# A change to a kernel

A Trainium2 kernel in raw Bass. Each change is traced through the code before it is run; then its result is given, and at the end why.

## The inputs

The reference program's inputs, by name, type and shape:

~~~text
x: float32 [3125, 128]
src: int32 [53125]
dst: int32 [53125]
edge_type_8: int32 [53125]
L0_gnn_W1: float32 [8, 128, 128]
L0_gnn_root1: float32 [128, 128]
L0_gnn_b1: float32 [128]
L0_gnn_W2: float32 [8, 128, 128]
L0_gnn_root2: float32 [128, 128]
L0_gnn_b2: float32 [128]
L0_gnn_W3: float32 [8, 128, 128]
L0_gnn_root3: float32 [128, 128]
L0_gnn_b3: float32 [128]
L1_gnn_W1: float32 [128, 128]
L1_gnn_b1: float32 [128]
L1_gnn_W2: float32 [128, 128]
L1_gnn_b2: float32 [128]
L1_gnn_gamma: float32 [128]
L1_gnn_beta: float32 [128]
~~~

## The kernel

This version passes the check below. Parts that the changes do not touch are left out, as marked.

~~~python
from contextlib import ExitStack
import concourse.bass as bass
from concourse import mybir
ALU = mybir.AluOpType
ACT = mybir.ActivationFunctionType
F32 = mybir.dt.float32
BF16 = mybir.dt.bfloat16
I32 = mybir.dt.int32
I16 = mybir.dt.int16
U8 = mybir.dt.uint8
AXIS_X = mybir.AxisListType.X
ds = bass.ds
P = 128
REL = 8
PARTS = 3
LAYERS = 4
GIN = LAYERS - 1
LAST_REL = GIN - 1
LN_EPS = 1e-5
BN_EPS = 1e-5
LAG = 2
# ... lines 22 to 26 left out
EARLY = 32
HALO = 64
SLOTS = 32
BATCH = 8
SELS = 32
CHUNK = 16
STAGES = 3
# ... lines 34 to 36 left out
BANKS = 2
H_BANKS = 3
A_BANKS = 3
REACH = 12
HOTS = 6
# ... lines 42 to 46 left out
WIDE = 512
XR_RING = 8
FILLS = 4
REGS = 16
FORE = 48
FORE_RING = 12
FORE_PACE = 2
# ... lines 54 to 59 stand in the diff
    tiles, blocks = cdiv(edges, P), cdiv(nodes, P)
    per_block = cdiv(edges, nodes)
    assert (blocks - 1) * per_block < tiles <= blocks * per_block
    assert tiles % CHUNK == 0 and edges == per_block * nodes
    assert all(sum(groups) == blocks for groups in SUM_BLOCKS)
    return tiles, blocks, per_block
def gnn_kernel(nc, x, src_t, dst_t, type_t, limits, w_rel, root_w, bias_w,
               gin_w1, gin_b1, gin_w2, gin_b2, gamma, beta, out, tables, recip_rows, EDGES):
    N, D = x.shape
    TILES, BLOCKS, DEG = plan(N, EDGES)
    LAST = BLOCKS - 1
    FULL = LAST * P
    ND_LAST = N - FULL
    NP = BLOCKS * P
    COLS = TILES + 1
    PAD_NODE = N + 5
    CHUNKS = TILES // CHUNK
    CHUNK_KEYS = CHUNK * P
    GROUPS = cdiv(BLOCKS, 4)
    assert REL * (PAD_NODE + 1) < 2 ** 15
    start_of = [P * (t - t % BATCH) // DEG - LEAD + STEP * (t % BATCH) for t in range(TILES)]
    FORE_STEP = start_of[BATCH] - start_of[0]
    fore_start = [FORE_STEP * (t // BATCH) + STEP * (t % BATCH) - FORE_LEAD for t in range(FORE)]
    FORE_SLACK = max(P * t // DEG - FORE_LEAD - s for t, s in enumerate(fore_start))
    assert all(P * t // DEG - FORE_LEAD >= s for t, s in enumerate(fore_start))
    FORE_LOW, FORE_HIGH = -DEG * FORE_LEAD, DEG * (FORE_SPAN - 1 - FORE_LEAD - FORE_SLACK) - (DEG - 1)
    SLACK = max(P * t // DEG - LEAD - start_of[t] for t in range(TILES))
    LOW, HIGH = -DEG * LEAD, DEG * (SPAN - 1 - LEAD - SLACK) - (DEG - 1)
# ... lines 88 to 91 left out
    def pieces(L, t):
        s, found = start_of[t], []
        for k, (b0, b1) in enumerate(span_of[L]):
# ... lines 95 to 102 left out
    assert all(pieces(L, last[L][k])[0][0] == k and len(pieces(L, last[L][k])) == 2
               for L in range(LAYERS) for k in range(SUMS[L] - 1))
    assert TILES % BATCH == 0 and TILES % REGS == 0 and all(last[L][SUMS[L] - 1] == TILES - 1 for L in range(LAYERS))
# ... lines 106 to 110 left out
    FULL_OUT = H_BANKS + A_BANKS
    TAIL_OUT = N - WIDE * FULL_OUT
    assert len(CHUNKS_OUT) == FULL_OUT + 1 and NA % 4 == 0
    dense_at, after = {}, 0
    for b in range(BLOCKS):
        for part in range(PARTS):
# ... lines 117 to 120 left out
    assert FORE % BATCH == 0
    def key_pieces(t):
        s, found = fore_start[t], []
        for j in range(KEY_BANKS):
            lo, hi = max(s, KEY_BANK * j), min(s + FORE_SPAN, KEY_BANK * (j + 1))
            if lo < hi:
                found.append((j, REL * (lo - KEY_BANK * j), REL * (lo - s), REL * (hi - lo)))
        return found
    KEY_BANKS = cdiv(fore_start[FORE - 1] + FORE_SPAN, KEY_BANK)
    key_tiles = [[t for t in range(FORE) if any(p[0] == j for p in key_pieces(t))] for j in range(KEY_BANKS)]
    assert KEY_BANK * KEY_BANKS <= P * SUM_BLOCKS[0][0] and FORE < first[0][1]
    head_order = [("fore", t) for t in range(FORE_RING)]
    for t in range(FORE_RING, FORE, FORE_PACE):
        head_order += [("tile", FORE + (t - FORE_RING) // FORE_PACE)] + [("fore", f) for f in range(t, t + FORE_PACE)]
    HEAD = FORE + (FORE - FORE_RING) // FORE_PACE
    for j in range(0, KEY_BANKS, 2):
        at = head_order.index(("fore", key_tiles[min(j + 1, KEY_BANKS - 1)][-1])) + 3
        head_order.insert(min(at, len(head_order)), ("banks", j))
# ... lines 139 to 144 stand in the diff
        def sb(name, shape, dt=F32):
            return ctx.enter_context(nc.sbuf_tensor(name, shape, dt))
        def sem(name):
            return ctx.enter_context(nc.semaphore(name))
        x_rows = sb("x_rows", [P, BLOCKS, D])
        xT = sb("xT", [P, NP])
        rows = sb("rows", [P, SLOTS, D])
        sel = sb("sel", [P, SELS, SPAN])
        sel_all = sel[:].rearrange("p a k -> p (a k)")
        w_all = sb("w_all", [P, GIN, REL + 1, D])
        w_gin = sb("w_gin", [P, 2, D])
        vecs = sb("vecs", [P, 8])
        stage = sb("stage", [P, STAGES, REL * D])
        iota = sb("iota", [P, EARLY + NP])
        idx = sb("idx", [P, COLS], I32)
        key_f = sb("key_f", [P, COLS])
        norm = sb("norm", [P, COLS])
        code_lo = sb("code_lo", [P, 2 * TILES])
        code, lo_f = code_lo[:, 0:TILES], code_lo[:, TILES:2 * TILES]
        wide = sb("wide", [P, 4 * P])
        ident = wide[:, 0:P]
        zeros = wide[:, P:3 * P].bitcast(BF16)
        ones = sb("ones", [P, P])
        halo = sb("halo", [1, HALO], I16)
        flag = sb("flag", [P, 2], I32)
        small = sb("small", [P, 8])
        ln_stat = sb("ln_stat", [P, BLOCKS, 6])
        ln_mv = sb("ln_mv", [P, BLOCKS, 2])
        ln_sd = sb("ln_sd", [P, BLOCKS])
        ln_rs = sb("ln_rs", [P, BLOCKS])
        ln_nm = sb("ln_nm", [P, BLOCKS])
        bn = sb("bn", [P, max(SUMS), 6])
        agg_s = sb("agg_s", [P, 2, 4 * P])
        hid = sb("hid", [P, 2, 4 * P])
        key_sums = hid
        count = sb("count", [P, 2, BATCH])
        col_i = sb("col_i", [P, 1], I32)
        rest = sb("rest", [P, 4 * P])
        OWN = 448
        early = sb("early", [P, OWN + BLOCKS * NA // 4])
        adjacency = early[:, OWN:OWN + BLOCKS * NA // 4].bitcast(U8).rearrange("p (b d) -> p b d", d=NA)
        clear = early[:, OWN:OWN + BLOCKS * NA // 4]
        dst_f = early[:, OWN - COLS:OWN]
# ... lines 188 to 191 left out
        dst_i = shared(COLS).bitcast(I32)
        src_i = shared(COLS).bitcast(I32)
        type_i = shared(COLS).bitcast(I32)
        tile_at = shared(COLS).bitcast(I32)
        hi_i = shared(COLS).bitcast(I32)
        xr_rows = shared(BLOCKS * D).rearrange("p (b f) -> p b f", f=D)
        iota_i = shared(EARLY + NP).bitcast(I32)
        all_sums = shared(NP)
        fore_rows = shared(FORE * D).rearrange("p (a f) -> p a f", f=D)
        fore_at = rest[:, 0:FORE].bitcast(I32)
        key_near = rest[:, FORE:2 * FORE]
        shift = rest[:, 2 * FORE:2 * FORE + 3 * P]
        assert taken[-1] <= OWN + BLOCKS * NA // 4
        xn0 = xr_rows
        KEYS = REL * FORE_SPAN
        fore_sel = early[:, taken[6]:taken[6] + FORE_RING * KEYS].rearrange("p (a k) -> p a k", k=KEYS)
        assert taken[7] - taken[6] == EARLY + NP and taken[8] - taken[6] >= FORE_RING * KEYS
        y_rows = xr_rows
        scratch = sb("scratch", [P, BLOCKS * PARTS * D // 2])
        chunks = scratch[:, 0:CHUNK_KEYS + 2 * HALO].bitcast(I16).rearrange("p (a k) -> p a k", a=2)
        HOT = BLOCKS * REACH
        hot = scratch[:, 0:HOTS * HOT // 2].bitcast(BF16).rearrange("p (a k) -> p a k", a=HOTS)
        low = scratch[:, HOTS * HOT // 2:HOTS * (HOT + P) // 2].bitcast(BF16).rearrange("p (a k) -> p a k", a=HOTS)
# ... lines 215 to 220 stand in the diff
        SPARE = FULL_OUT * WIDE
        spare = w_all[:].rearrange("p l r o -> p (l r o)").bitcast(BF16)
        in_stage = stage[:].rearrange("p a k -> p (a k)").bitcast(BF16)
        fills = [room[:, SPARE * n:SPARE * n + SPARE] for room in (in_stage, spare) for n in range(2)]
        assert 2 * SPARE <= 2 * D * ((GIN - 1) * (REL + 1) + REL)
# ... lines 226 to 232 stand in the diff
        y_turn = sel_all[:, 0:2 * 512].rearrange("p (a k) -> p a k", k=512)
        found = rows_flat[:, 0:CHUNK_KEYS]
        def bank(name):
            return ctx.enter_context(nc.psum_tensor(name, [P, 512], F32))
        ps_agg = [bank(f"ps_agg{n}") for n in range(BANKS)]
        ps_h = [bank(f"ps_h{n}") for n in range(H_BANKS)]
        ps_a = [bank(f"ps_a{n}") for n in range(A_BANKS)]
        ps_out = ps_h + ps_a + [ps_agg[(SUMS_TO[GIN] - 2) % BANKS]]
        ps_keys, ps_total, ps_base = ps_a[1], ps_a[0], ps_a[2]
        ps_after, ps_far = ps_a[0], ps_a[1]
# ... lines 243 to 272 left out
        s_fill = sem("s_fill")
# ... lines 274 to 291 left out
        s_xturn = sem("s_xturn")
        s_xT = sem("s_xT")
        s_row = [sem(f"s_row{n}") for n in range(SLOTS)]
        s_sel = sem("s_sel")
# ... lines 296 to 301 stand in the diff
        s_key_bank = sem("s_key_bank")
        s_key_used = sem("s_key_used")
        s_mm = sem("s_mm")
        s_sums = sem("s_sums")
# ... lines 306 to 308 left out
        s_evA = sem("s_evA")
        s_evD = sem("s_evD")
        s_stage = [sem(f"s_stage{n}") for n in range(STAGES)]
# ... lines 312 to 336 left out
        def nodes_of(b):
            return P if b < LAST else ND_LAST
        def wait_sums(eng, L, k, fast):
            if fast and k == SUMS[L] - 1:
                eng.wait_ge(s_mm, (TILES * (L + 1) - FORE) // BATCH)
# ... lines 342 to 345 left out
        def wait_bank(eng, L, k):
# ... lines 347 to 349 left out
            elif SUMS_TO[LAST_REL] <= earlier < SUMS_TO[GIN]:
# ... lines 351 to 353 left out
        def sums_of(L, k):
            return ps_agg[(SUMS_TO[L] + k) % BANKS][:, 0:P * SUM_BLOCKS[L][k]]
# ... lines 356 to 359 left out
        def table_of(L, b):
            return BLOCKS * L + b
        def block_of(b):
            return slice(P * b, P * b + P)
        def turn_x(pe, g):
# ... lines 365 to 368 left out
            for b in range(b0, b1):
                mm = nc.tensor.transpose(ps_agg[g % 2][:, P * (b - b0):P * (b - b0) + P], xn0[:, b, :], ident[:])
            mm.then_inc(s_xturn, 1)
        def transform(pe, L, b, half):
            if half == 0:
# ... lines 374 to 376 left out
                elif b == span_of[L - 1][sums_with[L - 1][b]][0]:
                    if b == 0 and L == 1:
                        pe.wait_ge(s_wr, 16 * (GIN - 1))
                    pe.wait_ge(s_close, SUMS_TO[L - 1] + sums_with[L - 1][b] + 1)
            earlier = 2 * table_of(L, b) + half - H_BANKS
            if earlier >= 0:
                pe.wait_ge((s_evA, s_evD)[earlier % 2], earlier // 2 + 1)
# ... lines 384 to 386 left out
        def open_sums(pe, L, k):
            wait_bank(pe, L, k)
            psum = sums_of(L, k)
            if L < GIN:
                nc.tensor.matmul(psum, w_all[:, L, REL, :], xT[:, nodes_in(L, k)], start=True, stop=False)
# ... lines 392 to 398 left out
        def sum_tile(pe, L, t):
            G = TILES * L + t
            if G % BATCH == 0:
                pe.wait_ge(s_sel, (G - FORE) // BATCH + 1)
            pe.wait_ge(s_row[G % SLOTS], 16 * ((G - FORE) // SLOTS + 1))
            for k, at, in_window, width in pieces(L, t):
                if t == first[L][k]:
                    open_sums(pe, L, k)
                mm = nc.tensor.matmul(sums_of(L, k)[:, at:at + width], rows[:, G % SLOTS, :],
                                      sel[:, G % SELS, in_window:in_window + width], start=False,
                                      stop=(t == last[L][k]))
                if t == last[L][k] and k < SUMS[L] - 1:
                    mm.then_inc(s_sums, 1)
            if t % BATCH == BATCH - 1:
                mm.then_inc(s_mm, 1)
        def fore_tile(pe, t):
            for j, at, in_window, width in key_pieces(t):
                if t == key_tiles[j][0]:
                    if j >= A_BANKS:
                        pe.wait_ge(s_key_bank, j - A_BANKS + 1)
                    nc.tensor.matmul(ps_a[j % A_BANKS][:], zeros[:, 0:P], zeros[:], start=True, stop=False)
            pe.wait_ge(s_fore_sel, t + 1)
            pe.wait_ge(s_fore_row[t // BATCH], 16 * BATCH)
            for j, at, in_window, width in key_pieces(t):
                mm = nc.tensor.matmul(ps_a[j % A_BANKS][:, at:at + width], fore_rows[:, t, :],
                                      fore_sel[:, t % FORE_RING, in_window:in_window + width], start=False,
                                      stop=(t == key_tiles[j][-1]))
            mm.then_inc(s_fore, 1)
        def key_banks(pe, j):
            banks = min(2, KEY_BANKS - j)
            pe.wait_ge(s_key_bank, j + banks)
            by_relation = key_sums[:, 0:banks, :].rearrange("p a (n r) -> p (a n) r", r=REL)
            for r in range(REL):
# ... lines 432 to 437 stand in the diff
                mm = nc.tensor.transpose(sums_of(LAST_REL, k)[:, P * n:P * n + P], hid[:, k % 2, P * n:P * n + P], ident[:])
            mm.then_inc(s_hturn, 1)
        def pairs(pe, a):
            pe.wait_ge(s_low, a + 1)
# ... lines 442 to 444 left out
            nc.tensor.matmul(ps_a[a % A_BANKS][:, 0:HOT], low[:, a % HOTS, :], hot[:, a % HOTS, :],
# ... lines 446 to 453 left out
        def dense(pe, b, part):
            wait_dense(pe, b, part)
            if b == 0 and part == 0:
                pe.wait_ge(s_evA, BLOCKS * GIN)
                pe.wait_ge(s_evD, BLOCKS * GIN)
                pe.wait_ge(s_add, TILES)
            for q in range(FULL_OUT):
                mm = nc.tensor.matmul(ps_out[q][:], xp[:, b, part, :], fill_of(b)[:, WIDE * q:WIDE * q + WIDE],
                                      start=(b == 0 and part == 0), stop=False)
            if part == PARTS - 1:
                mm.then_inc(s_dense, 1)
        def dense_tail(pe, b):
# ... lines 466 to 469 left out
            for part in range(PARTS):
                mm = nc.tensor.matmul(ps_out[FULL_OUT][:, 0:TAIL_OUT], xp[:, b, part, :], fill_tail[:, b, :],
                                      start=(b == 0 and part == 0), stop=(b == LAST and part == PARTS - 1))
            if b == LAST:
                mm.then_inc(s_out, 1)
        def dense_last(pe, q):
            for part in range(PARTS):
                if q == 0:
                    wait_dense(pe, LAST, part)
                mm = nc.tensor.matmul(ps_out[q][:], xp[:, LAST, part, :], fill_of(LAST)[:, WIDE * q:WIDE * q + WIDE],
                                      start=False, stop=(part == PARTS - 1))
            mm.then_inc(s_out, 1)
# ... lines 482 to 491 left out
        def gin_first(pe, k):
            pe.wait_ge(s_close, SUMS_TO[GIN] + k + 1)
# ... lines 494 to 509 left out
        def scalar_xT(act, g):
            b0, b1 = x_groups[g]
            act.wait_ge(s_xturn, g + 1)
            nc.scalar.copy(xT[:, P * b0:P * b1], ps_agg[g % 2][:, 0:P * (b1 - b0)]).then_inc(s_xT, 1)
        def scalar_norm(act, g):
            b0, b1 = x_groups[g]
            act.wait_ge(s_nm0, g + 1)
            for b in range(b0, b1):
                done = nc.scalar.activation(xn0[:, b, :], x_rows[:, b, :], ACT.Relu, bias=ln_nm[:, b:b + 1],
                                            scale=ln_rs[:, b:b + 1])
            done.then_inc(s_xn, 1)
        def key_whole(act, j):
# ... lines 522 to 524 left out
            nc.scalar.copy(key_sums[:, j % 2, :], ps_a[j % A_BANKS][:]).then_inc(s_key_bank, 1)
        def evacuate(eng, copy, L, b, half):
            H = table_of(L, b)
            eng.wait_ge(s_h, 2 * H + half + 1)
            if H >= STAGES:
                eng.wait_ge(s_stage[H % STAGES], 32 * (H // STAGES))
            copy(stage[:, H % STAGES, 512 * half:512 * half + 512], half_bank(L, b, half)[:]
                 ).then_inc((s_evA, s_evD)[half], 1)
        def close_rel(act, L, k, fast):
            wait_sums(act, L, k, fast)
            nc.scalar.activation(xT[:, nodes_in(L, k)], sums_of(L, k), ACT.Relu,
                                 bias=vecs[:, L:L + 1]).then_inc(s_close, 1)
        def close_hid(act, k, fast):
# ... lines 538 to 540 left out
            nc.scalar.activation(hid[:, k % 2, 0:P * SUM_BLOCKS[LAST_REL][k]], sums_of(LAST_REL, k), ACT.Relu,
# ... lines 542 to 546 left out
        def close_ln(act, k, fast):
# ... lines 548 to 551 left out
            for b in range(b0, b1):
                mine = xr_ring[:, b % XR_RING, :] if fast else xr_rows[:, b, :]
                done = nc.scalar.activation(mine, x_rows[:, b, :], ACT.Relu, bias=ln_nm[:, b:b + 1],
                                            scale=ln_rs[:, b:b + 1])
            done.then_inc(s_xr, 1)
# ... lines 557 to 559 left out
        def rest_of(k):
            b0, b1 = span_of[LAST_REL][k]
            return rest[:, 0:D * (b1 - b0)].rearrange("p (b f) -> p b f", f=D)
# ... lines 563 to 565 left out
        def part0(act, k):
            act.wait_ge(s_xr, k + 1)
            nc.scalar.copy(part_of(k, 0), ring_of(k)).then_inc(s_p0, 1)
        def part1(act, k):
            act.wait_ge(s_r1, k + 1)
            nc.scalar.copy(part_of(k, 1), rest_of(k)).then_inc(s_p1, 1)
# ... lines 572 to 577 stand in the diff
                act.wait_ge(s_dense, b - FILLS + 1)
            nc.scalar.copy(fill_of(b), adjacency[:, b, 0:SPARE]).then_inc(s_fill, 1)
        def fill_rest(act):
            nc.scalar.copy(fill_tail, adjacency[:, :, SPARE:N]).then_inc(s_tail, 1)
        def close_agg(act, k, fast):
            wait_sums(act, GIN, k, fast)
            if k >= 2:
                act.wait_ge(s_w1, k - 1)
            nc.scalar.copy(agg_s[:, k % 2, 0:P * SUM_BLOCKS[GIN][k]], sums_of(GIN, k)).then_inc(s_close, 1)
        def close_gin(act, k):
            W = P * SUM_BLOCKS[GIN][k]
# ... lines 589 to 591 left out
            nc.scalar.activation(xT[:, nodes_in(GIN, k)], ps_h[1][:, 0:W], ACT.Identity,
                                 bias=vecs[:, 4:5]).then_inc(s_z, 1)
        def hots(act, a):
# ... lines 595 to 599 left out
            if a >= HOTS:
                act.wait_ge(s_step, a - HOTS + 1)
            nc.scalar.activation(hot[:, a % HOTS, :], apart[:, a % 2, :], ACT.Relu, bias=ones[:, 0:1], scale=-1.0
                                 ).then_inc(s_hot, 1)
        def away(act, a):
            if a >= 2:
                act.wait_ge(s_hot, a - 1)
            nc.scalar.activation(apart[:, a % 2, :], iota[:, EARLY:EARLY + HOT], ACT.Abs, bias=code[:, a:a + 1]
# ... lines 608 to 620 left out
        def scalar_layer(act, L, fast, behind_first=None):
            for k in range(SUMS[L]):
                if k == 1 and behind_first:
                    behind_first()
                if L < LAST_REL:
                    close_rel(act, L, k, fast)
                    for b in range(*span_of[L][k]):
                        evacuate(act, nc.scalar.copy, L + 1, b, 0)
                elif L == LAST_REL:
                    close_hid(act, k, fast)
                    close_sd(act, k)
                    close_ln(act, k, fast)
                else:
                    close_agg(act, k, fast)
                    close_gin(act, k)
        def stats_x(dve, g):
            b0, b1 = x_groups[g]
            dve.wait_ge(s_x[g], 16)
            for b in range(b0, b1):
                done = nc.vector.bn_stats(ln_stat[:, b, :], x_rows[:, b, :])
            done.then_inc(s_stat, 1)
            dve.wait_ge(s_stat, g + 1)
            for b in range(b0, b1):
                done = nc.vector.bn_aggr(ln_mv[:, b, :], ln_stat[:, b, :])
            done.then_inc(s_mv, 1)
        def norm_x(dve, g):
# ... lines 647 to 650 left out
            nc.vector.scalar_tensor_tensor(ln_nm[:, b0:b1], ln_mv[:, b0:b1, 0], -1.0, ln_rs[:, b0:b1],
                                           ALU.mult, ALU.mult).then_inc(s_nm0, 1)
        def fore_select(dve, t):
            if t % BATCH == 0:
                dve.wait_ge(s_norm, t // BATCH + 1)
            if t >= FORE_RING:
# ... lines 657 to 662 stand in the diff
                dve.wait_ge(s_chunk[c % 2], 16 * (c // 2 + 1))
            done = nc.vector.tensor_scalar(match[:, t % BATCH, :], chunks[:, c % 2, at:at + 2 * P], key_f[:, t:t + 1],
                                           0.0, ALU.is_equal, ALU.add, accum_out=count[:, t // BATCH % 2, t % BATCH:t % BATCH + 1])
            if t % BATCH == BATCH - 1:
                done.then_inc(s_match, 1)
        def norm_batch(dve, g):
            dve.wait_ge(s_match, g + 1)
            nc.vector.reciprocal(norm[:, BATCH * g:BATCH * g + BATCH], count[:, g % 2, :]).then_inc(s_norm, 1)
        def select(dve, L, t):
            G = TILES * L + t
            if t % BATCH == 0:
                if G >= FORE + SELS:
                    dve.wait_ge(s_mm, (G - FORE - SELS) // BATCH + 1)
                if L == 0:
                    dve.wait_ge(s_norm, t // BATCH + 1)
# ... lines 678 to 684 stand in the diff
                done.then_inc(s_sel, 1)
        def close_residual(dve, k):
            b0, b1 = span_of[LAST_REL][k]
            dve.wait_ge(s_hturn, k + 1)
            nc.vector.tensor_tensor(x_rows[:, b0:b1, :].rearrange("p b f -> p (b f)"),
                                    sums_of(LAST_REL, k),
                                    x_rows[:, b0:b1, :].rearrange("p b f -> p (b f)"), ALU.add).then_inc(s_x1, 1)
            dve.wait_ge(s_x1, k + 1)
            for b in range(b0, b1):
                done = nc.vector.bn_stats(ln_stat[:, b, :], x_rows[:, b, :])
            done.then_inc(s_stat, 1)
            dve.wait_ge(s_stat, GROUPS + k + 1)
            for b in range(b0, b1):
                done = nc.vector.bn_aggr(ln_mv[:, b, :], ln_stat[:, b, :])
            done.then_inc(s_mv, 1)
        def close_rstd(dve, k):
# ... lines 701 to 704 left out
            nc.vector.scalar_tensor_tensor(ln_nm[:, b0:b1], ln_mv[:, b0:b1, 0], -1.0, ln_rs[:, b0:b1],
                                           ALU.mult, ALU.mult).then_inc(s_nm, 1)
# ... lines 707 to 719 left out
        def close_stats(dve, k):
            b0, b1 = span_of[GIN][k]
            dve.wait_ge(s_z, k + 1)
            nc.vector.bn_stats(bn[:, k, :], xT[:, P * b0:P * (b1 - 1) + nodes_of(b1 - 1)]).then_inc(s_bn, 1)
        def code_block(dve):
            nc.vector.tensor_scalar(hi_i, src_i, 7, None, ALU.arith_shift_right).then_inc(s_code, 1)
        def code_low(dve):
            dve.wait_ge(s_code, 1)
            nc.vector.scalar_tensor_tensor(lo_f, hi_i[:, 0:TILES], -float(P), src_i[:, 0:TILES], ALU.mult, ALU.add
                                           ).then_inc(s_code, 1)
        def code_whole(dve):
            nc.vector.scalar_tensor_tensor(code, hi_i[:, 0:TILES], -float(REACH), code, ALU.mult, ALU.subtract
                                           ).then_inc(s_code, 1)
        def code_pads(dve):
# ... lines 734 to 743 left out
        def lows(dve, a):
            if a >= HOTS:
                dve.wait_ge(s_step, a - HOTS + 1)
            nc.vector.tensor_scalar(low[:, a % HOTS, :], iota[:, EARLY:EARLY + P], lo_f[:, a:a + 1], None, ALU.is_equal
                                    ).then_inc(s_low, 1)
        def add(dve, a, node):
# ... lines 750 to 754 left out
            mine = adjacency[:, :, ds(node, REACH)]
# ... lines 756 to 767 left out
        def store_rows(sp, L, b):
            H = table_of(L, b)
            rows_out = h_tables[L][REL * P * b:REL * P * (b + 1), :].rearrange("(p r) o -> p r o", r=REL)
            rows_in = stage[:, H % STAGES, :].rearrange("p (r o) -> p r o", o=D)
            sp.wait_ge(s_evA, H + 1)
            sp.dma_start(rows_out[:, 0:4, :], rows_in[:, 0:4, :]).then_inc(s_stage[H % STAGES], 16)
            sp.wait_ge(s_evD, H + 1)
            sp.dma_start(rows_out[:, 4:8, :], rows_in[:, 4:8, :]).then_inc(s_stage[H % STAGES], 16)
# ... lines 776 to 780 left out
        def load_chunk(sp, c):
            sp.dma_start(chunks[:, c % 2, :], key_rows[0:1, CHUNK_KEYS * c:CHUNK_KEYS * (c + 1) + 2 * HALO].broadcast_to(
                [P, CHUNK_KEYS + 2 * HALO])).then_inc(s_chunk[c % 2], 16)
        def wait_table(pool, L):
            if L == GIN:
                pool.wait_ge(s_xr_out, 16 * SUMS[LAST_REL])
                return
            for n in range(STAGES):
                pool.wait_ge(s_stage[n], 32 * len([H for H in range(BLOCKS * (L + 1)) if H % STAGES == n]))
# ... lines 790 to 796 left out
        def _(sp):
# ... lines 798 to 811 left out
            sp.dma_start(w_all[:, 0, 0:REL, :], w_rel[0].rearrange("r f o -> f r o")).then_inc(s_w0, 16)
# ... lines 813 to 818 left out
            sp.dma_start(key_rows[0:1, HALO + whole * P * P:HALO + COLS * P].rearrange("o (p k) -> (o p) k", k=P),
                         key_turn[0:COLS - whole * P, whole, :]).then_inc(s_key_out, 16)
            sp.dma_start(key_rows[0:1, 0:HALO], halo[:]).then_inc(s_key_out, 16)
# ... lines 822 to 837 left out
            def load_w():
                for L in range(1, GIN):
                    sp.dma_start(w_all[:, L, 0:REL, :], w_rel[L].rearrange("r f o -> f r o")).then_inc(s_wr, 16)
# ... lines 841 to 859 left out
            with sp.Else():
# ... lines 861 to 866 left out
                for L in range(1, GIN):
# ... lines 868 to 871 left out
            for q in range(GROUPS):
                b0, b1 = x_groups[q]
                n = nodes_of(b1 - 1)
# ... lines 875 to 879 left out
        def _(pool):
# ... lines 881 to 886 left out
            nc.gpsimd.iota(tile_at[:], pattern=[[P, COLS]], base=0, channel_multiplier=0).then_inc(s_pool_const, 1)
            nc.gpsimd.iota(fore_at, pattern=[[REL * FORE_STEP, FORE // BATCH], [REL * STEP, BATCH]], base=-REL * FORE_LEAD,
                           channel_multiplier=0).then_inc(s_pool_const, 1)
            nc.gpsimd.iota(iota_i, pattern=[[1, EARLY + NP]], base=-EARLY, channel_multiplier=0).then_inc(s_pool_const, 1)
            pool.wait_ge(s_src, 32)
            pool.wait_ge(s_x0, 16 * GROUPS)
            for t in range(FORE):
                pool.indirect_dma_start(fore_rows[:, t, :], None, x0_table,
                                        bass.IndirectOffsetOnAxis(ap=src_i[:, t:t + 1], axis=0)
# ... lines 896 to 898 left out
            fast = pool.value_load(flag[0:1, 0:1], min_val=0, max_val=1)
            def gather(L, slot, column, landed):
                table = h_tables[L] if L < GIN else xr_table
                pool.indirect_dma_start(rows[:, slot, :], None, table,
# ... lines 903 to 914 stand in the diff
                    wait_table(pool, L)
                    with pool.Fori(0, TILES) as t:
                        pool.wait_ge(g_idx, TILES * L + t + 1)
                        pool.sem_inc(g_asked, 1)
                        gather(L, 0, col_i[:], g_row)
        @block.scalar
        def _(act):
            act.dma_start(dst_i, dst_t[:, 0:COLS]).then_inc(s_edges, 16)
            act.dma_start(type_i[:], type_t[:, 0:COLS]).then_inc(s_src, 16)
            act.dma_start(src_i[:], src_t[:, 0:COLS]).then_inc(s_src, 16)
# ... lines 925 to 927 left out
            whole = COLS // P
# ... lines 929 to 933 left out
            nc.scalar.copy(key_turn[:, 0:whole, :], ps_keys[:, 0:whole * P].rearrange("p (q k) -> p q k", k=P)
                           ).then_inc(s_key_copy, 1)
            nc.scalar.copy(key_turn[0:COLS - whole * P, whole, :],
                           ps_keys[0:COLS - whole * P, whole * P:whole * P + P]).then_inc(s_key_copy, 1)
            scalar_xT(act, 0)
            for g in range(GROUPS):
                if g + 1 < GROUPS:
                    scalar_xT(act, g + 1)
                for b in range(*x_groups[g]):
                    evacuate(act, nc.scalar.copy, 0, b, 0)
                    evacuate(act, nc.scalar.copy, 0, b, 1)
                if g == 2:
                    act.wait_ge(s_pool_const, 5)
                    nc.scalar.copy(iota[:], iota_i).then_inc(s_iota, 1)
            act.wait_ge(s_w, 16 * (GIN + GIN + 2 + 4))
            act.wait_ge(s_flag, 1)
            fast = act.value_load(flag[0:1, 0:1], min_val=0, max_val=1)
            with act.If(fast != 0):
                for j in range(KEY_BANKS):
                    key_whole(act, j)
                def clear_adjacency():
                    act.wait_ge(s_key_out, 48)
# ... lines 956 to 961 stand in the diff
                    act.wait_ge(s_clear, BLOCKS)
                    own = adjacency[:, 0, 0:P]
# ... lines 964 to 970 stand in the diff
                        hots(act, t)
                    for k in range(SUMS[1]):
                        if last[1][k] + 1 == t:
                            close_rel(act, 1, k, True)
                    for b in range(BLOCKS):
                        if turn_of(1, b, 0) + 1 == t:
                            evacuate(act, nc.scalar.copy, 2, b, 0)
# ... lines 978 to 982 left out
                for b in range(BLOCKS):
                    todo.append((0 if b < FILLS else dense_at[b - FILLS, PARTS - 1] + 1, b, fill, (b,)))
                todo.append((1, 0, fill_rest, ()))
                for when, n, work, given in sorted(todo, key=lambda item: item[:2]):
                    work(act, *given)
# ... lines 988 to 993 left out
            with act.Else():
                act.wait_ge(s_x0, 16 * GROUPS)
                for L in range(LAYERS):
                    index = idx if L < GIN else src_i
                    with act.Fori(0, TILES) as t:
                        act.wait_ge(g_mm, BLOCKS * TILES * L + BLOCKS * t + 1)
                        nc.scalar.copy(col_i[:], index[:, ds(t, 1)]).then_inc(g_idx, 1)
# ... lines 1001 to 1011 left out
        def _(dve):
# ... lines 1013 to 1022 left out
            nc.vector.tensor_scalar(dst_pad, dst_i, 0.0, float(PAD_NODE + 1), ALU.is_lt, ALU.mult
# ... lines 1024 to 1030 left out
            nc.vector.scalar_tensor_tensor(key_f[:], dst_f, float(REL), type_i[:], ALU.mult, ALU.add
# ... lines 1032 to 1036 left out
            dst, after, far = dst_f[:, 0:TILES], ps_after[:, 0:TILES], ps_far[:, 0:TILES]
            dve.wait_ge(s_pool_const, 3)
            nc.vector.scalar_tensor_tensor(dev, dst, float(DEG), tile_at[:, 0:TILES], ALU.mult, ALU.subtract
                                           ).then_inc(s_broke, 1)
            dve.wait_ge(s_base, 1)
            nc.vector.tensor_tensor(code, dst, ps_base[:, 0:TILES], ALU.subtract).then_inc(s_diff, 1)
            dve.wait_ge(s_shifted, 1)
            nc.vector.tensor_tensor(broke[:, 0, :], after, dst, ALU.is_lt)
            dve.wait_ge(s_diff, 1)
            nc.vector.tensor_scalar(broke[:, 4, :], code, float(REACH - 1), None, ALU.is_gt).then_inc(s_diff, 1)
# ... lines 1047 to 1052 stand in the diff
            nc.vector.tensor_tensor(broke[:, 1, :], far, dst, ALU.is_le).then_inc(s_broke, 1)
            dve.wait_ge(s_diff, 2)
            nc.vector.scalar_tensor_tensor(broke[:, 4, :], dst, float(N), broke[:, 4, :], ALU.is_lt, ALU.mult)
            dve.wait_ge(s_broke, 2)
            nc.vector.scalar_tensor_tensor(broke[:, 1, :], dst, float(N), broke[:, 1, :], ALU.is_lt, ALU.mult
                                           ).then_inc(s_broke, 1)
            dve.wait_ge(s_broke, 3)
            nc.vector.reduce_sum(small[:, 0:1], all_broke, AXIS_X).then_inc(s_metric, 1)
            nc.vector.scalar_tensor_tensor(idx[:], src_i[:], float(REL), type_i[:], ALU.mult, ALU.add
                                           ).then_inc(s_idx, 1)
            dve.wait_ge(s_pool_const, 4)
            nc.vector.tensor_tensor(key_near, key_f[:, 0:FORE], fore_at, ALU.subtract).then_inc(s_near, 1)
            dve.wait_ge(s_total, 1)
            nc.vector.tensor_scalar(flag[:, 0:1], ps_total[:, 0:1], 0.0, None, ALU.is_equal).then_inc(s_flag, 1)
            dve.wait_ge(s_flag, 1)
            fast = dve.value_load(flag[0:1, 0:1], min_val=0, max_val=1)
            with dve.If(fast != 0):
# ... lines 1070 to 1078 left out
                match_to(min(CHUNK * 2, FORE + BATCH))
# ... lines 1080 to 1083 left out
                match_to(FORE + BATCH)
                for t in range(FORE, HEAD + SELS - BATCH, BATCH):
# ... lines 1086 to 1088 left out
                    for f in range(FORE_RING + FORE_PACE * (t - FORE), min(FORE_RING + FORE_PACE * (t - FORE + BATCH), FORE)):
                        fore_select(dve, f)
                    done_to = t + BATCH
                AHEAD = SELS - BATCH
                for s in range(done_to, turn_of(0, LAST, 1) + AHEAD + 1):
# ... lines 1094 to 1102 stand in the diff
                dve.wait_ge(s_match, TILES // BATCH)
                nc.vector.tensor_copy(base_i[0:1, :], dst_f[0:1, 0:TILES]).then_inc(s_base_i, 1)
                dve.wait_ge(s_base_i, 1)
                AHEAD = ADD_BEHIND - A_BEHIND
# ... lines 1107 to 1132 left out
                for s in range(TILES):
                    select(dve, L, s)
                    while todo and todo[0][0] <= s:
                        when, n, work, given = todo.pop(0)
                        work(dve, *given)
                for when, n, work, given in todo:
                    work(dve, *given)
# ... lines 1140 to 1147 left out
            with dve.Else():
                dve.wait_ge(s_iota, 1)
                nc.vector.memset(norm[:], 0.0).then_inc(g_found, 1)
                for c in range(CHUNKS):
                    dve.wait_ge(s_chunk[c % 2], 16 * (c // 2 + 1))
                    with dve.Fori(0, TILES) as t:
                        step = 3 * TILES * c + 3 * t
                        dve.wait_ge(g_found, step + 1)
                        nc.vector.tensor_scalar(found, chunks[:, c % 2, HALO:HALO + CHUNK_KEYS], key_f[:, ds(t, 1)],
                                                None, ALU.is_equal).then_inc(g_found, 1)
# ... lines 1158 to 1163 left out
                nc.vector.tensor_scalar(norm[:], norm[:], 1.0, None, ALU.max).then_inc(g_count, 1)
                dve.wait_ge(g_count, 1)
                nc.vector.reciprocal(norm[:], norm[:]).then_inc(g_count, 1)
                dve.wait_ge(g_count, 2)
                dve.sem_inc(g_add, 1)
                for L in range(LAYERS):
# ... lines 1170 to 1173 left out
                    with dve.Fori(0, TILES) as t:
                        for b in range(BLOCKS):
                            step = BLOCKS * TILES * L + BLOCKS * t + b
                            dst = dst_f[:, ds(t, 1)]
                            if L < GIN:
                                nc.vector.tensor_scalar(sel_all[:, 0:P], iota[:, EARLY + P * b:EARLY + P * b + P], dst, norm[:, ds(t, 1)],
                                                        ALU.is_equal, ALU.mult).then_inc(g_sel, 1)
                            else:
                                nc.vector.tensor_scalar(sel_all[:, 0:P], iota[:, EARLY + P * b:EARLY + P * b + P], dst, None,
                                                        ALU.is_equal).then_inc(g_sel, 1)
                            dve.wait_ge(g_mm, step + 2)
                            dve.wait_ge(g_add, step + 1)
                            nc.vector.tensor_tensor(all_sums[:, block_of(b)], all_sums[:, block_of(b)],
                                                    ps_a[0][:, 0:P], ALU.add).then_inc(g_add, 1)
# ... lines 1188 to 1197 left out
                dve.wait_ge(s_bn, SUMS[GIN])
                nc.vector.bn_aggr(small[:, 1:3], bn[:, 0:SUMS[GIN], :].rearrange("p b s -> p (b s)")).then_inc(s_fin, 1)
# ... lines 1200 to 1202 left out
            nc.vector.tensor_tensor(small[:, 5:6], small[:, 4:5], vecs[:, 5:6], ALU.mult).then_inc(s_fin, 1)
            dve.wait_ge(s_fin, 3)
            nc.vector.tensor_tensor(small[:, 7:8], small[:, 1:2], small[:, 5:6], ALU.mult).then_inc(s_fin, 1)
# ... lines 1206 to 1208 left out
            for q in range(GROUPS):
                b0, b1 = x_groups[q]
                dve.wait_ge(s_yturn, q + 1)
                nc.vector.tensor_tensor(y_rows[:, b0:b1, :].rearrange("p b f -> p (b f)"),
                                        ps_agg[q % BANKS][:, 0:D * (b1 - b0)],
                                        x_rows[:, b0:b1, :].rearrange("p b f -> p (b f)"), ALU.add).then_inc(s_yout, 1)
        @block.tensor
        def _(pe):
# ... lines 1217 to 1219 left out
            for q in range(cdiv(COLS, P)):
                n = min(P, COLS - P * q)
                mm = nc.tensor.transpose(ps_keys[0:n, P * q:P * q + P], key_f[:, P * q:P * q + n], ident[:])
            mm.then_inc(s_key_turn, 1)
# ... lines 1224 to 1234 left out
            shifted(ps_far, HALO)
# ... lines 1236 to 1248 left out
            pe.wait_ge(s_w, 16 * (GIN + GIN + 2 + 4))
# ... lines 1250 to 1252 left out
            with pe.If(fast != 0):
# ... lines 1254 to 1257 left out
                    elif what == "tile":
                        sum_tile(pe, 0, n)
                    else:
                        key_banks(pe, n)
# ... lines 1262 to 1267 stand in the diff
                            for half in range(2):
                                if turn_of(L, b, half) == t:
                                    transform(pe, L + 1, b, half)
# ... lines 1271 to 1273 left out
                                transform(pe, L + 1, b, half)
                for a in range(TILES - A_BEHIND, TILES):
                    pairs(pe, a)
# ... lines 1277 to 1282 stand in the diff
                    for b in range(LAST):
                        for part in range(PARTS):
                            if dense_at[b, part] == t:
                                dense(pe, b, part)
# ... lines 1287 to 1291 left out
                for b in range(LAST):
                    for part in range(PARTS):
# ... lines 1294 to 1306 left out
            with pe.Else():
                pe.sem_inc(g_mm, 1)
                for L in range(LAYERS):
                    with pe.Fori(0, TILES) as t:
                        pe.wait_ge(g_row, 16 * TILES * L + 16 * t + 16)
                        for b in range(BLOCKS):
# ... lines 1313 to 1315 left out
                            nc.tensor.matmul(ps_a[0][:, 0:P], rows[:, 0, :], sel_all[:, 0:P], start=True, stop=True
                                             ).then_inc(g_mm, 1)
                    pe.wait_ge(g_add, BLOCKS * TILES * (L + 1) + 1)
                    for k in range(SUMS[L]):
                        open_sums(pe, L, k)
                        nc.tensor.matmul(sums_of(L, k), ident[:], all_sums[:, nodes_in(L, k)], start=False,
# ... lines 1322 to 1331 left out
            for q in range(GROUPS):
# ... lines 1333 to 1336 left out
                for b in range(b0, b1):
                    at = P * (b - b0)
                    mm = nc.tensor.transpose(ps_agg[q % BANKS][:, at:at + P], y_turn[:, q % 2, at:at + P], ident[:])
                mm.then_inc(s_yturn, 1)
def kernel(x, src, dst, edge_type_8, L0_gnn_W1, L0_gnn_root1, L0_gnn_b1, L0_gnn_W2, L0_gnn_root2, L0_gnn_b2,
# ... lines 1342 to 1346 left out
    N, D = x.shape
# ... lines 1348 to 1354 left out
    j, late = t // per_block, t % per_block >= LAG
# ... lines 1356 to 1379 left out
~~~

## The check

Each version is built for the chip and then run in the instruction-level simulator with its race detector on. The run must end, and the outputs must be finite and agree with the reference within bounds. A version can fail by a data race, a semaphore race, a deadlock, NaN or inf, wrong values, a read of memory that it has not written, or a refusal by the build. The simulator fills memory that was never written with NaN and refuses most reads of bytes that still belong to an earlier tile.

## Change 1, to the kernel above

~~~diff
--- before.py
+++ after.py
@@ -54,6 +54,10 @@
 FORE_SPAN = 48
 FORE_LEAD = 18
 KEY_BANK = 64
+LATE_TILES = 7
+LATE_BLOCKS = 2
+LATE_AT = 96
+LATE_SUM = 10
 def cdiv(a, b):
     return -(-a // b)
 def plan(nodes, edges):
@@ -139,6 +143,10 @@
     assert HEAD < last[0][0] and HEAD - FORE < SELS
     key_rows = nc.dram_tensor("key_rows", (1, HALO + COLS * P), I16, kind="Internal").ap()
     h_tables = [nc.dram_tensor(f"h_table{l}", (NP * REL, D), F32, kind="Internal").ap() for l in range(GIN)]
+    NOT_LATE = P * (BLOCKS - LATE_BLOCKS)
+    late_blocks = range(BLOCKS - LATE_BLOCKS, BLOCKS)
+    LATE_KEYS = REL * KEY_BANK
+    assert LATE_TILES < BATCH and 2 * LATE_BLOCKS >= 2 and P * LATE_TILES < DEG * KEY_BANK
     x0_table = nc.dram_tensor("x0_table", (NP, D), F32, kind="Internal").ap()
     xr_table = nc.dram_tensor("xr_table", (NP, D), F32, kind="Internal").ap()
     with ExitStack() as ctx:
@@ -215,6 +223,15 @@
         apart = scratch[:, HOTS * (HOT + P) // 2:HOTS * (HOT + P) // 2 + 2 * HOT].rearrange("p (a k) -> p a k", a=2)
         xp = scratch[:].bitcast(BF16).rearrange("p (b a f) -> p b a f", a=PARTS, f=D)
         base_i = key_f[:, 0:TILES].bitcast(I32)
+        late = sb("late", [P, 3, LATE_TILES])
+        late_idx, late_norm, late_src = late[:, 0, :].bitcast(I32), late[:, 1, :], late[:, 2, :]
+        room = CHUNK_KEYS + 2 * HALO
+        late_edges = scratch[:, room:room + LATE_BLOCKS * LATE_KEYS].rearrange("p (a k) -> p a k", k=LATE_KEYS)
+        room += LATE_BLOCKS * LATE_KEYS
+        late_from = scratch[:, room:room + 2 * LATE_BLOCKS * P].rearrange("p (a k) -> p a k", a=2)
+        room += 2 * LATE_BLOCKS * P
+        late_to = scratch[:, room:room + 2 * LATE_KEYS].rearrange("p (a k) -> p a k", a=2)
+        assert room + 2 * LATE_KEYS <= BLOCKS * PARTS * D // 2 and HOTS * (HOT + P) // 2 + 2 * HOT <= CHUNK_KEYS + 2 * HALO
         key_turn = agg_s[:, 0, 0:2 * P].bitcast(I16).rearrange("p (q k) -> p q k", k=P)
         match = agg_s[:].rearrange("p a k -> p (a k)").bitcast(BF16).rearrange("p (a k) -> p a k", a=BATCH)
         xr_ring = agg_s[:].rearrange("p a (b f) -> p (a b) f", f=D)
@@ -226,7 +243,8 @@
         fill_tail = code_lo[:].bitcast(BF16)[:, 0:BLOCKS * TAIL_OUT].rearrange("p (b d) -> p b d", d=TAIL_OUT)
         rows_flat = rows[:].rearrange("p a k -> p (a k)")
         dst_pad = rows_flat[:, 0:COLS]
-        all_broke = rows_flat[:, COLS:COLS + 5 * TILES + 2 * FORE]
+        all_broke = rows_flat[:, COLS:COLS + 5 * TILES + 2 * FORE + LATE_TILES]
+        late_broke = all_broke[:, 5 * TILES + 2 * FORE:]
         broke = all_broke[:, 0:5 * TILES].rearrange("p (a t) -> p a t", t=TILES)
         fore_broke = all_broke[:, 5 * TILES:5 * TILES + 2 * FORE].rearrange("p (a t) -> p a t", t=FORE)
         dev = norm[:, 0:TILES]
@@ -296,6 +314,10 @@
         s_nm0 = sem("s_nm0")
         s_x0 = sem("s_x0")
         s_near = sem("s_near")
+        s_late_made = sem("s_late_made")
+        s_late_used = sem("s_late_used")
+        s_late_sums = sem("s_late_sums")
+        s_late_edges = sem("s_late_edges")
         s_fore_sel = sem("s_fore_sel")
         s_fore = sem("s_fore")
         s_fore_row = [sem(f"s_fore_row{n}") for n in range(FORE // BATCH)]
@@ -432,6 +454,23 @@
                 mm = nc.tensor.matmul(sums_of(0, 0)[:, KEY_BANK * j:KEY_BANK * (j + banks)], w_all[:, 0, r, :],
                                       by_relation[:, :, r], start=False, stop=False)
             mm.then_inc(s_key_used, 1)
+        def late_pairs(pe, t):
+            pe.wait_ge(s_late_made, t + 2)
+            for n in range(LATE_BLOCKS):
+                mm = nc.tensor.matmul(ps_a[n][:], late_from[:, t % 2, P * n:P * n + P], late_to[:, t % 2, :],
+                                      start=(t == 0), stop=(t == LATE_TILES - 1))
+            mm.then_inc(s_late_used, 1)
+        def late_sums(pe, L):
+            pe.wait_ge(s_evA, BLOCKS * (L + 1))
+            pe.wait_ge(s_evD, BLOCKS * (L + 1))
+            pe.wait_ge(s_late_edges, LATE_BLOCKS)
+            for n, b in enumerate(late_blocks):
+                count, slot = nodes_of(b), table_of(L, b) % STAGES
+                by_relation = late_edges[0:count, n, :].rearrange("p (n r) -> p n r", r=REL)
+                for r in range(REL):
+                    mm = nc.tensor.matmul(sums_of(L, 0)[:, 0:KEY_BANK], stage[0:count, slot, D * r:D * r + D],
+                                          by_relation[:, :, r], start=False, stop=False)
+            mm.then_inc(s_late_sums, 1)
         def turn_back(pe, k):
             pe.wait_ge(s_close, SUMS_TO[LAST_REL] + k + 1)
             for n in range(SUM_BLOCKS[LAST_REL][k]):
@@ -572,6 +611,7 @@
         def fill(act, b):
             if b == 0:
                 act.wait_ge(s_add, TILES)
+                act.wait_ge(s_late_sums, GIN - 1)
                 for n in range(STAGES):
                     act.wait_ge(s_stage[n], 32 * len([H for H in range(BLOCKS * GIN) if H % STAGES == n]))
             if b >= FILLS:
@@ -657,6 +697,19 @@
                 dve.wait_ge(s_fore, t - FORE_RING + 1)
             nc.vector.tensor_scalar(fore_sel[:, t % FORE_RING, :], iota[:, EARLY:EARLY + KEYS], key_near[:, t:t + 1],
                                     norm[:, t:t + 1], ALU.is_equal, ALU.mult).then_inc(s_fore_sel, 1)
+        def late_columns(dve):
+            n = LATE_TILES
+            nc.vector.scalar_tensor_tensor(late_idx, src_i[:, 0:n], float(NOT_LATE), idx[:, 0:n], ALU.is_lt, ALU.mult)
+            nc.vector.scalar_tensor_tensor(late_norm, src_i[:, 0:n], float(NOT_LATE), norm[:, 0:n], ALU.is_lt, ALU.mult)
+            nc.vector.tensor_copy(late_src, src_i[:, 0:n]).then_inc(s_late_made, 1)
+        def late_tile(dve, t):
+            dve.wait_ge(s_late_made, t + 1)
+            if t >= 2:
+                dve.wait_ge(s_late_used, t - 1)
+            nc.vector.tensor_scalar(late_from[:, t % 2, :], iota[:, EARLY + NOT_LATE:EARLY + NOT_LATE + LATE_BLOCKS * P],
+                                    late_src[:, t:t + 1], None, ALU.is_equal)
+            nc.vector.tensor_scalar(late_to[:, t % 2, :], iota[:, EARLY:EARLY + LATE_KEYS], key_f[:, t:t + 1],
+                                    norm[:, t:t + 1], ALU.is_equal, ALU.mult).then_inc(s_late_made, 1)
         def match_tile(dve, t):
             c, at = t // CHUNK, P * (t % CHUNK)
             if t % CHUNK == 0:
@@ -678,7 +731,8 @@
             mine, dst = sel[:, G % SELS, :], dst_f[:, t:t + 1]
             here = iota[:, EARLY + start_of[t]:EARLY + start_of[t] + SPAN]
             if L < GIN:
-                done = nc.vector.tensor_scalar(mine, here, dst, norm[:, t:t + 1], ALU.is_equal, ALU.mult)
+                weight = late_norm[:, t:t + 1] if L and t < LATE_TILES else norm[:, t:t + 1]
+                done = nc.vector.tensor_scalar(mine, here, dst, weight, ALU.is_equal, ALU.mult)
             else:
                 done = nc.vector.tensor_scalar(mine, here, dst, None, ALU.is_equal)
             if t % BATCH == BATCH - 1:
@@ -903,12 +957,25 @@
                                         bass.IndirectOffsetOnAxis(ap=column, axis=0)).then_inc(landed, 16)
             with pool.If(fast != 0):
                 for L in range(GIN):
-                    wait_table(pool, L)
+                    if L == 0:
+                        wait_table(pool, L)
+                    else:
+                        for n in range(STAGES):
+                            before = [H for H in range(table_of(L, late_blocks[0])) if H % STAGES == n]
+                            pool.wait_ge(s_stage[n], 32 * len(before))
+                        pool.wait_ge(s_late_made, 1)
                     for t in range(0 if L else FORE, TILES):
                         G = TILES * L + t
+                        if L and t == LATE_TILES:
+                            wait_table(pool, L)
                         if G % BATCH == 0 and G >= FORE + SLOTS:
                             pool.wait_ge(s_mm, (G + BATCH - SLOTS - FORE) // BATCH)
-                        gather(L, G % SLOTS, idx[:, t:t + 1], s_row[G % SLOTS])
+                        if L and t < LATE_TILES:
+                            pool.indirect_dma_start(rows[:, G % SLOTS, :], None, h_tables[L][0:REL * NOT_LATE, :],
+                                                    bass.IndirectOffsetOnAxis(ap=late_idx[:, t:t + 1], axis=0)
+                                                    ).then_inc(s_row[G % SLOTS], 16)
+                        else:
+                            gather(L, G % SLOTS, idx[:, t:t + 1], s_row[G % SLOTS])
             with pool.Else():
                 pool.wait_ge(g_count, 2)
                 for L in range(LAYERS):
@@ -956,6 +1023,7 @@
                     act.wait_ge(s_x0, 16 * GROUPS)
                     act.wait_ge(s_fore, FORE)
                     act.wait_ge(s_code, CODES)
+                    act.wait_ge(s_late_made, 1)
                     for b in range(BLOCKS):
                         nc.scalar.copy(clear[:, NA // 4 * b:NA // 4 * (b + 1)],
                                        wide[:, P:P + 1].to_broadcast([P, NA // 4])).then_inc(s_clear, 1)
@@ -964,7 +1032,12 @@
                     own = bass.AP(own.tensor, own.offset, [own.ap[0], [NA + P, LAST], [1, P]])
                     nc.scalar.copy(own, ident.unsqueeze(1).to_broadcast([P, LAST, P])).then_inc(s_clear, 1)
                     nc.scalar.copy(adjacency[:, LAST, FULL:N], ident[:, 0:ND_LAST]).then_inc(s_clear, 1)
-                scalar_layer(act, 0, True, clear_adjacency)
+                def after_first():
+                    clear_adjacency()
+                    act.wait_ge(s_late_used, LATE_TILES)
+                    for n in range(LATE_BLOCKS):
+                        nc.scalar.copy(late_edges[:, n, :], ps_a[n][:]).then_inc(s_late_edges, 1)
+                scalar_layer(act, 0, True, after_first)
                 act.wait_ge(s_match, TILES // BATCH)
                 for t in range(turn_of(1, LAST, 1) + 2):
                     if t < TILES:
@@ -1047,6 +1120,7 @@
             dve.wait_ge(s_broke, 1)
             nc.vector.tensor_scalar(broke[:, 2, :], dev, float(LOW), None, ALU.is_lt)
             nc.vector.tensor_scalar(broke[:, 3, :], dev, float(HIGH), None, ALU.is_gt)
+            nc.vector.tensor_scalar(late_broke, key_f[:, 0:LATE_TILES], float(LATE_KEYS), None, ALU.is_ge)
             nc.vector.tensor_scalar(fore_broke[:, 0, :], dev[:, 0:FORE], float(FORE_LOW), None, ALU.is_lt)
             nc.vector.tensor_scalar(fore_broke[:, 1, :], dev[:, 0:FORE], float(FORE_HIGH), None, ALU.is_gt)
             dve.wait_ge(s_shifted, 2)
@@ -1094,9 +1168,12 @@
                     if s < TILES:
                         select(dve, 0, s)
                         match_to(s + BATCH + 1)
-                    for n, work in enumerate((code_block, code_low, code_whole, code_pads)):
-                        if s == done_to + BATCH * n:
+                    for n, work in enumerate((late_columns, code_block, code_low, code_whole, code_pads)):
+                        if s == done_to + 2 * n:
                             work(dve)
+                    for t in range(LATE_TILES):
+                        if s == LATE_AT + 2 * t + BATCH:
+                            late_tile(dve, t)
                     for b in range(BLOCKS):
                         if turn_of(0, b, 1) + AHEAD == s:
                             evacuate(dve, nc.vector.tensor_copy, 1, b, 1)
@@ -1262,6 +1339,10 @@
                 for L in range(LAST_REL):
                     for t in range(0 if L else HEAD, TILES):
                         sum_tile(pe, L, t)
+                        if L == 0 and t in range(LATE_AT, LATE_AT + 2 * LATE_TILES, 2):
+                            late_pairs(pe, (t - LATE_AT) // 2)
+                        if L and t == LATE_SUM:
+                            late_sums(pe, L)
                         if L == 1 and t >= A_BEHIND:
                             pairs(pe, t - A_BEHIND)
                         for b in range(BLOCKS):
@@ -1277,6 +1358,8 @@
                 L = LAST_REL
                 for t in range(TILES):
                     sum_tile(pe, L, t)
+                    if t == LATE_SUM:
+                        late_sums(pe, L)
                     for k in range(SUMS[L]):
                         if last[L][k] + 3 == t:
                             turn_back(pe, k)
~~~

### Trace

1. Hunks in order.
 - Constants: LATE_TILES=7, LATE_BLOCKS=2, LATE_AT=96, LATE_SUM=10.
 - NOT_LATE, late_blocks, LATE_KEYS=512 and an assert.
 - SBUF `late` [P,3,7], plus views late_edges, late_from and late_to in `scratch`.
 - all_broke grows by 7 columns.
 - Four semaphores.
 - PE: late_pairs writes ps_a[0] and ps_a[1]; late_sums reads `stage` and late_edges, adding into sums_of(L,0).
 - fill waits s_late_sums.
 - DVE: late_columns, late_tile; select takes late_norm for L 1 and 2, t<7.
 - Pool: shorter wait and late_idx for seven gathers.
 - ACT: clear waits s_late_made; after_first copies ps_a to late_edges.
 - DVE: late_broke; code steps at spacing 2; late_tile calls.
 - PE: calls in the layer loops.

2. Sizes. The asserts and views fit 25 blocks with D=128, and DEG 17 with TILES 416. Scratch then has 25*3*64=4800 columns. room starts at 2048+128=2176; late_edges ends at 3200, late_from at 3712, late_to at 4736, within 4800. The old hot, low and apart views end at 6*428/2+600=1884, under 2176. The build asserts state both conditions. `late` costs 84 bytes per partition. The comprehension variable `room` in `fills` has its own scope.

3. The arithmetic. late_from row e is 1 where src equals 2944+column; late_to is norm where key_f equals the column. The product over edges is [node, key], with key = 8*dst+type. late_sums uses lhsT stage[0:count, slot, 128r:] and rhs `by_relation[:, :, r]`, 64 columns at stride 8, giving [feature, dst 0..63]. sums_of(L,0) starts at node 0, so the columns match. Gathered late edges have weight 0 through `is_lt` times norm, and index 0 is a valid, stored row. Every late edge is counted once. The last block has count below 128, so unwritten edges rows are not used.

4. Could a key in the first seven tiles reach 512? late_broke adds such entries to all_broke, whose sum decides the flag, so the slow path takes that case. late_broke is issued before the second s_broke increment, and reduce_sum waits s_broke 3. Its region ends near 417+2080+96+7=2600 of 4096 columns. All seven columns are written before the reduction.

5. late_columns at s=done_to. range(48,90,8) ends at 88, so done_to=96. It reads idx (DVE, before the s_flag wait), norm of batch 0 (select waited s_norm) and src_i. Three writes, the last increments s_late_made. The kernel already signals a run of ops by its last on this strict FIFO. Does clear_adjacency overwrite src_i first? `act.wait_ge(s_late_made, 1)` closes that. The code steps now run at 98, 100, 102, 104 in the same order, with code_low still waiting s_code 1.

6. late_tile slots. t=0 at s=104 waits s_late_made 1 and makes it 2; late_pairs(0) waits 2. t=2 at s=108 waits s_late_used 1, which is late_pairs(0), last reader of slot 0. t=6 at s=116 waits 5, that is late_pairs(4) after PE tile 104. Can PE reach it? Tile 104 needs the select batch 104..111, signalled at s=111. For t=2, tile 96 needs the batch ending 103, done. The chain turns.

7. Could PE be held before tile 104 by a DVE evacuation set at s=116, behind late_tile, or later? Evacuations stand at turn_of(0,b,1)+24, so a block turned at tile 92 or later would have to be needed by a transform before late_pairs(4) at tile 104. transform(b,0) needs half 1 of block b-2, three transforms earlier. That is a cycle only if four consecutive turns fall inside 92..103.

8. ps_a ownership. key_banks makes PE wait until every key bank has been copied by ACT, and the head ends at HEAD=66, before tile 96. late_pairs opens each bank with start at t=0; they are separate banks, so one start cannot clear the other's bits. ACT copies after s_late_used 7. The next writer is pairs(0) in layer 1. Its hot operand is made by ACT after scalar_layer(0), hence after these copies, but its wait is in lines left out. late_edges is read only after s_late_edges 2.

9. Does ACT, waiting in after_first for tile 108, block PE? It stands after close and half-0 evacuation of k=0. Group 1 closes much later, near twice 68 tiles, so nothing before tile 108 needs it. clear waits s_code, which DVE supplies by s=104 without ACT.

10. `stage` lifetime. For L=1, the late blocks are H=48 and 49 (slots 0 and 1). The next owners are H=51 and 52, table 2 blocks 1 and 2. Their evacuation follows a transform, which follows s_close of layer 1 k=0, which follows s_sums on tile last[1][0], issued on PE after late_sums at t=10. The Trainium skill's tensor page states that matmuls complete in program order, so the reads come first. For L=2 the next writer is fill, and the added `s_late_sums, GIN - 1` wait of 2 covers it. Producers are covered by s_evA and s_evD at 25*(L+1).

11. The same chain guards late_edges against part0: xp is written after s_xr, itself after layer 2's first sums. 

12. Pool. `before` counts H under table_of(L,23); each s_stage waits 32 per use. Could a later store fill the count early? A slot's next evacuate waits 32*(H//3) first, so in-flight stores never mix between uses. The table AP is h_tables[L][0:8*2944], disjoint from the stores of blocks 23 and 24, and the largest index is 8*2943+7. At t=7 wait_table runs in full. Row slots: G=416 waits s_mm 43, which is tile 391, last user of slots 0..7.

13. Does late_sums add a cycle? sum_tile at t=10 already needs rows gathered after the full wait_table, which needs every store and evacuation. Its new waits are then met, apart from s_late_edges, settled in layer 0.

14. No certain fault stands. The riskiest new access is the direct read of `stage`, closed by the s_evA and s_evD waits before it and by s_sums or s_late_sums after it. The remaining doubt is turn spacing in step 7 and the unseen wait of pairs. The forecast is a pass.

Verdict before the run: it passes the check (chance of passing: 80 in 100).

### Result

The version passed the check. It also gave the right result on a Trainium2 chip.

## Why change 1 passed

A near version failed with a data race:

~~~text
RaceCondition: Single-core race (core 0)
READ(stage) without proper synchronization with prior op WRITE(stage) which is Activation instruction #1029, but this READ is only synchronized with Activation instructions through #1028.
Prior Instruction I-7357 : ACT TensorCopy wait:S[s_stage2]>=800 out=[dt.bfloat16@stage_set:[[6144, 128], [1, 3072]]] in=[dt.uint8@early_set+1792:[[80192, 128], [1, 3072]]]  update:S[s_fill]++1
[cut]
~~~

From that version to this one:

~~~diff
--- before.py
+++ after.py
@@ -317,4 +317,5 @@
         s_late_made = sem("s_late_made")
         s_late_used = sem("s_late_used")
+        s_late_sums = sem("s_late_sums")
         s_late_edges = sem("s_late_edges")
         s_fore_sel = sem("s_fore_sel")
@@ -468,6 +469,7 @@
                 by_relation = late_edges[0:count, n, :].rearrange("p (n r) -> p n r", r=REL)
                 for r in range(REL):
-                    nc.tensor.matmul(sums_of(L, 0)[:, 0:KEY_BANK], stage[0:count, slot, D * r:D * r + D],
-                                     by_relation[:, :, r], start=False, stop=False)
+                    mm = nc.tensor.matmul(sums_of(L, 0)[:, 0:KEY_BANK], stage[0:count, slot, D * r:D * r + D],
+                                          by_relation[:, :, r], start=False, stop=False)
+            mm.then_inc(s_late_sums, 1)
         def turn_back(pe, k):
             pe.wait_ge(s_close, SUMS_TO[LAST_REL] + k + 1)
@@ -610,4 +612,5 @@
             if b == 0:
                 act.wait_ge(s_add, TILES)
+                act.wait_ge(s_late_sums, GIN - 1)
                 for n in range(STAGES):
                     act.wait_ge(s_stage[n], 32 * len([H for H in range(BLOCKS * GIN) if H % STAGES == n]))
~~~

The weak place is `stage`. In layer 2, `late_sums` reads its late slots after tile `LATE_SUM`, while `fill` reuses the same bytes through `in_stage`. Its old waits, `s_add` and `s_stage`, cover the additions and the table stores. Neither says that PE has finished the new matmuls. `late_sums` waits for the evacuations that write `stage`, but that orders the read only after ACT's and DVE's earlier work.

The near version had only that. Its message names an ACT copy of 3072 bf16 elements per partition from `early_set` into `stage_set`, waiting `S[s_stage2]>=800` and updating `s_fill`. That is `fill`, since 800 is 32 for each of the 25 uses of slot 2. The other side is only called READ(stage), synchronized through ACT #1028 and not #1029. The new `late_sums` matmuls are the likely reader.

The differing lines are `mm.then_inc(s_late_sums, 1)` and `act.wait_ge(s_late_sums, GIN - 1)`. The calls for L=1 and L=2 bring the count to 2, so the first `fill` follows the last read. One increment on the last matmul suffices: the Trainium skill's TensorE page says matmuls complete in program order.

The message and the code give the rule: a write into reused memory must be ordered after the other engines' reads of it. The chip run of this version was right; the near version on the chip is not run.

The trace in hindsight. The forecast was right. Step 10 decided it: it gave the second reuse of `stage` to `fill` and closed it with the wait for 2. One clause is false: step 3 speaks of unwritten edges rows, but `late_pairs` fills all 128 rows of each bank and ACT copies them all to `late_edges`; `count` only leaves out the rows past the last node. The forecast does not rest on it. Step 7's turn spacing stayed open because `turn_of` is left out; the pass settles that no cycle formed. Step 8's wait of `pairs` on its `hot` operand, step 10's `wait_sums` and step 9's closing time of the second group also rested on left-out lines or an estimate; the clean run agrees with them.

To carry over. When a change adds a late read of a buffer that another engine later reuses, check that the reusing write is ordered after that read, by a wait on it or on a later increment that covers it, since waits for the buffer's producers and stores do not cover it.
